# Mamba block with conditioned layer norm, selective scan and gated residual

A Trainium2 kernel in raw Bass, and a series of changes to it. Each change is traced through the code, then its result is given.

The batch is cut into groups of BG = 2 sequences and the inner channels into NC chunks of 128 partitions. `over_groups` unrolls the first two and last two groups in Python and runs the rest in a hardware loop, with each engine executing its own step per group and chunk. The tensor engine does the transposes, the projections and the sum over states. The scalar engine evaluates the Exp and Ln chains, the vector engine the convolution and the scan, gpsimd the gating products and the residual, and the sync engine the transfers. All order between engines comes from counting semaphores. Buffers such as `u` and `xdbl` alternate by group parity, `h` has four slots, and eight PSUM banks are shared out among the matmul outputs.

## The inputs

The reference program's inputs, by name, type and shape:

~~~text
x: float32 [64, 128, 512]
cond_2048: float32 [64, 1024]
L0_cond_ln_g: float32 [512]
L0_cond_ln_b: float32 [512]
L0_cond_ada_w: float32 [1536, 1024]
L0_cond_ada_b: float32 [1536]
L0_cond_in_proj_w: float32 [2048, 512]
L0_cond_conv_w: float32 [1024, 4]
L0_cond_conv_b: float32 [1024]
L0_cond_x_proj_w: float32 [96, 1024]
L0_cond_dt_proj_w: float32 [1024, 64]
L0_cond_dt_proj_b: float32 [1024]
L0_cond_A_log: float32 [1024, 16]
L0_cond_D_param: float32 [1024]
L0_cond_out_proj_w: float32 [512, 1024]
~~~

## The kernel

This version passes the check below.

~~~python
from contextlib import ExitStack
import concourse.bass as bass
from concourse import mybir
P = 128
def mamba_block(nc, x, c_t, ln_g, ln_b, ada_wt, ada_b_col, ada_b_gate, in_wt, conv_w, conv_b, xproj_wt, dt_wt,
                dt_b, a_log, d_param, out_wt, eye, out):
    F32 = mybir.dt.float32
    ACT = mybir.ActivationFunctionType
    ALU = mybir.AluOpType
    B, S, D = x.shape
    DI = in_wt.shape[1] // 2
    RB = xproj_wt.shape[2]
    R = dt_wt.shape[0]
    N = (RB - R) // 2
    TAPS = conv_w.shape[2]
    KC = c_t.shape[0]
    BG = 2
    G = B // BG
    T = BG * S
    KD = D // P
    NC = DI // P
    HN = N // 2
    U = HN * T
    NH = 4
    EPS = 1e-5
    SILU_LOW = -40.0
    SOFTPLUS_HIGH = 30.0
    FRONT = {0: (0, 1), 1: (2, 3), 2: (4, 5), 3: (6, 7)}
    bc_dram = nc.dram_tensor("bc_rows", (2, 2 * N, T), F32, kind="Internal").ap()
    gate_dram = nc.dram_tensor("gate_rows", (B, D), F32, kind="Internal").ap()
    x_g = x.rearrange("(g b) t d -> g t b d", b=BG)
    out_g = out.rearrange("(g b) t d -> g t b d", b=BG)
    ctx = ExitStack()
    with ctx:
        def sb(name, shape):
            return ctx.enter_context(nc.sbuf_tensor(name, shape, F32))
        def sem(name):
            return ctx.enter_context(nc.semaphore(name))
        w_in = sb("w_in", [P, KD, 2 * DI])
        w_out = sb("w_out", [P, NC, D])
        w_x = sb("w_x", [P, NC, RB])
        w_dt = sb("w_dt", [P, DI])
        a_neg = sb("a_neg", [P, NC, N])
        cw = sb("cw", [P, NC, TAPS])
        cb = sb("cb", [P, NC])
        dtb = sb("dtb", [P, NC])
        dpar = sb("dpar", [P, NC])
        lng = sb("lng", [P, KD])
        lnb = sb("lnb", [P, KD])
        adb = sb("adb", [P, 2 * KD])
        ident = sb("ident", [P, P])
        eps_t = sb("eps_t", [P, 1])
        mod_a = sb("mod_a", [P, KD, B])
        mod_b = sb("mod_b", [P, KD, B])
        x_ln = sb("x_ln", [P, BG, D])
        st6 = sb("st6", [P, BG, 6])
        mv = sb("mv", [P, BG, 2])
        rstd = sb("rstd", [P, BG])
        xn = sb("xn", [P, 2, KD, T])
        acc = sb("acc", [P, 2, T])
        sig_u = sb("sig_u", [P, 2, T])
        u = sb("u", [P, 2, NC, T])
        xdbl = sb("xdbl", [P, 2, T])
        b_bc = sb("b_bc", [P, N, T])
        c_bc = sb("c_bc", [P, N, T])
        sp = sb("sp", [P, T])
        dt = sb("dt", [P, 2, T])
        xdt = sb("xdt", [P, 2, T])
        z_c = sb("z_c", [P, 2, T])
        sig_z = sb("sig_z", [P, 2, T])
        dec = sb("dec", [P, 2, HN, BG, S])
        h = sb("h", [P, NH, U])
        x_res = sb("x_res", [P, BG, D])
        gate = sb("gate", [P, BG, D])
        og = sb("og", [P, BG, D])
        pb = [ctx.enter_context(nc.psum_tensor(f"pb{i}", [P, 512], F32)) for i in range(8)]
        ps_in = pb[0:2]
        ps_dt = pb[2][:, 0:T]
        ps_z = pb[3][:, 0:T]
        ps_y = pb[4:6]
        ps_o = pb[6:8]
        ps_x = pb[0]
        b_flat = b_bc[:, :, :].rearrange("p n t -> p (n t)")
        c_flat = c_bc[:, :, :].rearrange("p n t -> p (n t)")
        h_flat = h[:, :, :].rearrange("p a n -> p (a n)")
        dec_flat = dec[:, :, :, :, :].rearrange("p a n b t -> p (a n b t)")
        ada_w = [flat[:, j * 3 * D:(j + 1) * 3 * D]
                 for flat in (b_flat, h_flat, dec_flat) for j in range(flat.shape[1] // (3 * D))][0:KC]
        used = [0]
        def lend(rows, n):
            used[0] += n
            return c_flat[0:rows, used[0] - n:used[0]]
        cond, cond_s = lend(P, KC * B), lend(P, KC * B)
        gate_bias, gate_rows = lend(B, D), lend(B, D)
        mod_t = lend(P, KD * B).rearrange("p (k b) -> p k b", k=KD)
        s_cond = sem("cond_loaded")
        s_small = sem("small_loaded")
        s_ada = sem("ada_loaded")
        s_wts = sem("weights_loaded")
        s_gb = sem("gate_bias_loaded")
        s_zeroed = sem("zeroed")
        s_eps = sem("eps_ready")
        s_cmin = sem("cond_clamped")
        s_csig = sem("cond_sigmoid_part")
        s_csilu = sem("cond_silu")
        s_ada_mm = sem("ada_products")
        s_gate_row = sem("gate_row_ready")
        s_gate_st = sem("gate_rows_stored")
        s_adb1 = sem("scale_bias_plus_one")
        s_modt = sem("mod_b_part")
        s_mod = sem("mod_ready")
        s_aexp = sem("a_exp")
        s_aneg = sem("a_neg_ready")
        s_xl = sem("x_loaded")
        s_st = sem("stats_taken")
        s_var = sem("var_ready")
        s_lnv = sem("ln_var")
        s_rstd = sem("rstd_ready")
        s_xhat = sem("xhat_ready")
        s_tr = sem("xhat_transposed")
        s_xn = sem("xn_ready")
        s_xin = sem("in_proj_x")
        s_acc = sem("conv_started")
        s_tap = sem("conv_tap")
        s_conv = sem("conv_ready")
        s_sgu = sem("sigmoid_u_part")
        s_sigu = sem("sigmoid_u")
        s_u = sem("u_ready")
        s_xp = sem("x_proj")
        s_xd = sem("xdbl_ready")
        s_bcst = sem("bc_rows_stored")
        s_bl = [sem(f"b_loaded{k}") for k in range(2)]
        s_cl = [sem(f"c_loaded{k}") for k in range(2)]
        s_dtp = sem("dt_proj")
        s_q = sem("softplus_clamped")
        s_e = sem("softplus_exp")
        s_l = sem("softplus_log")
        s_dt = sem("dt_ready")
        s_xdt = sem("xdt_ready")
        s_dec = sem("decay_ready")
        s_dbu = sem("input_term_ready")
        s_scan = sem("states_ready")
        s_hc = sem("weighted_states_ready")
        s_y = sem("y_unit_summed")
        s_z = sem("in_proj_z")
        s_zc = sem("z_clamped")
        s_sgz = sem("sigmoid_z_part")
        s_sigz = sem("sigmoid_z")
        s_w = sem("silu_z")
        s_yd = sem("y_with_skip")
        s_yz = sem("gated_y_ready")
        s_gl = sem("gate_loaded")
        s_xrl = sem("x_res_loaded")
        s_oc = sem("out_proj_chunk")
        s_og = sem("gated_out")
        s_res = sem("result_ready")
        s_out = sem("result_stored")
        def need(eng, s, v):
            if not (isinstance(v, int) and v <= 0):
                eng.wait_ge(s, v)
        def exists(g):
            return not (isinstance(g, int) and g >= G)
        def later(g, c, k):
            return g + (c + k) // NC, (c + k) // NC, (c + k) % NC
        def over_groups(eng, step):
            for g in (0, 1):
                for c in range(NC):
                    step(g, g % 2, c)
            with eng.Fori(1, G // 2 - 1) as i:
                for half in (0, 1):
                    for c in range(NC):
                        step(2 * i + half, half, c)
            for g in (G - 2, G - 1):
                for c in range(NC):
                    step(g, g % 2, c)
        block = ctx.enter_context(nc.Block())
        @block.sync
        def _(eng):
            def load_x(g):
                eng.dma_start(x_ln[:, :, :], x_g[g]).then_inc(s_xl, 16)
            def store_bc(g, par):
                need(eng, s_xd, g + 1)
                eng.dma_start(bc_dram[par], xdbl[R:RB, par, :]).then_inc(s_bcst, 16)
                eng.wait_ge(s_bcst, 16 * (g + 1))
            def spread(dst, par, row, done):
                rows = bc_dram[par, row:row + HN, :].rearrange("n t -> (n t)")[None, :]
                eng.dma_start(dst.rearrange("p n t -> p (n t)"), rows.to_broadcast([P, U])).then_inc(done, 16)
            def load_b(par, k):
                spread(b_bc[:, k * HN:(k + 1) * HN, :], par, k * HN, s_bl[k])
            def load_c(par, k):
                spread(c_bc[:, k * HN:(k + 1) * HN, :], par, N + k * HN, s_cl[k])
            def load_out_operands(g):
                eng.dma_start(x_res[:, :, :], x_g[g]).then_inc(s_xrl, 16)
                rows = gate_g[g][None, :]
                eng.dma_start(gate[:, :, :].rearrange("p b d -> p (b d)"),
                              rows.to_broadcast([P, BG * D])).then_inc(s_gl, 16)
            def store_out(g):
                need(eng, s_res, BG * (g + 1))
                eng.dma_start(out_g[g], x_res[:, :, :]).then_inc(s_out, 16)
                need(eng, s_out, 16 * (g + 1))
            gate_g = gate_dram.rearrange("(g b) d -> g (b d)", b=BG)
            eng.dma_start(cond, c_t.rearrange("k p b -> p k b")).then_inc(s_cond, 16)
            load_x(0)
            small = [(ident[:, :], eye), (a_neg[:, :, :], a_log), (cw[:, :, :], conv_w), (cb[:, :], conv_b),
                     (dtb[:, :], dt_b), (dpar[:, :], d_param), (lng[:, :], ln_g), (lnb[:, :], ln_b),
                     (adb[:, :], ada_b_col), (w_x[:, :, :], xproj_wt.rearrange("k p r -> p k r")),
                     (w_dt[0:R, :], dt_wt)]
            assert len(small) == SMALL
            for dst, src in small:
                eng.dma_start(dst, src).then_inc(s_small, 16)
            eng.dma_start(gate_bias, ada_b_gate.to_broadcast([B, D])).then_inc(s_gb, 16)
            for k in range(KC):
                eng.dma_start(ada_w[k], ada_wt[k]).then_inc(s_ada, 16)
            eng.dma_start(w_in[:, :, :], in_wt.rearrange("(k p) e -> p k e", p=P)).then_inc(s_wts, 16)
            eng.dma_start(w_out[:, :, :], out_wt.rearrange("(k p) e -> p k e", p=P)).then_inc(s_wts, 16)
            eng.wait_ge(s_gate_row, 1)
            eng.dma_start(gate_dram, gate_rows).then_inc(s_gate_st, 16)
            eng.wait_ge(s_gate_st, 16)
            eng.wait_ge(s_mod, 2)
            eng.wait_ge(s_tr, KD)
            load_x(1)
            store_bc(0, 0)
            for k in range(2):
                load_b(0, k)
                load_c(0, k)
            load_out_operands(0)
            def step(g, par, c):
                if c == 0 and exists(g + 2):
                    need(eng, s_tr, KD * (g + 2))
                    load_x(g + 2)
                if c == 3 and not (isinstance(g, int) and g == 0):
                    store_out(g - 1)
                    need(eng, s_og, BG * g)
                    load_out_operands(g)
                if c == 6 and exists(g + 1):
                    store_bc(g + 1, 1 - par)
                if c == 7 and exists(g + 1):
                    for k in range(2):
                        need(eng, s_dbu, 2 * (NC * g + c) + k + 1)
                        load_b(1 - par, k)
                        need(eng, s_hc, 2 * (NC * g + c) + k + 1)
                        load_c(1 - par, k)
            over_groups(eng, step)
            store_out(G - 1)
        @block.tensor
        def _(pe):
            def transposes(g):
                need(pe, s_xhat, BG * (g + 1))
                need(pe, s_conv, NC * g)
                need(pe, s_xd, g)
                for k in range(KD):
                    for b in range(BG):
                        last = nc.tensor.transpose(ps_in[k // 2][:, (k % 2) * T + b * S:(k % 2) * T + (b + 1) * S],
                                                   x_ln[:, b, k * P:(k + 1) * P], ident[:, :])
                    last.then_inc(s_tr, 1)
            def in_proj_x(g, par, e):
                if e == 0:
                    need(pe, s_xn, BG * KD * (g + 1))
                if e >= 2:
                    need(pe, s_conv, NC * g + e - 1)
                for k in range(KD):
                    last = nc.tensor.matmul(ps_in[e % 2][:, 0:T], w_in[:, k, e * P:(e + 1) * P], xn[:, par, k, :],
                                            start=(k == 0), stop=(k == KD - 1))
                last.then_inc(s_xin, 1)
            def x_proj(g, par):
                need(pe, s_conv, NC * (g + 1))
                need(pe, s_u, NC * (g + 1))
                for e in range(NC):
                    last = nc.tensor.matmul(ps_x[0:RB, 0:T], w_x[:, e, :], u[:, par, e, :],
                                            start=(e == 0), stop=(e == NC - 1))
                last.then_inc(s_xp, 1)
            def dt_proj(g, par, c):
                if c == 0:
                    need(pe, s_xd, g + 1)
                need(pe, s_dt, NC * g + c)
                nc.tensor.matmul(ps_dt, w_dt[:, c * P:(c + 1) * P], xdbl[:, par, :],
                                 start=True, stop=True).then_inc(s_dtp, 1)
            def in_proj_z(g, par, c):
                need(pe, s_zc, NC * g + c)
                for k in range(KD):
                    last = nc.tensor.matmul(ps_z, w_in[:, k, DI + c * P:DI + (c + 1) * P], xn[:, par, k, :],
                                            start=(k == 0), stop=(k == KD - 1))
                last.then_inc(s_z, 1)
            def sum_states(g, c, k):
                need(pe, s_hc, 2 * (NC * g + c) + k + 1)
                if k == 0:
                    need(pe, s_yd, NC * g + c - 1)
                for n in range(HN):
                    last = nc.tensor.matmul(ps_y[c % 2][:, 0:T], ident[:, :],
                                            h[:, (2 * c + k) % NH, n * T:(n + 1) * T],
                                            start=(k == 0 and n == 0), stop=(k == 1 and n == HN - 1))
                last.then_inc(s_y, 1)
            def out_proj(g, par, c):
                need(pe, s_yz, NC * g + c + 1)
                if c == 0:
                    need(pe, s_og, BG * g)
                for b in range(BG):
                    last = nc.tensor.matmul(ps_o[b][:, 0:D], u[:, par, c, b * S:(b + 1) * S], w_out[:, c, :],
                                            start=(c == 0), stop=(c == NC - 1))
                last.then_inc(s_oc, 1)
            pe.wait_ge(s_csilu, 1)
            pe.wait_ge(s_ada, 16 * KC)
            for m in range(2 * KD):
                for k in range(KC):
                    last = nc.tensor.matmul(ps_in[0][:, m * B:(m + 1) * B], ada_w[k][:, m * P:(m + 1) * P],
                                            cond_s[:, k * B:(k + 1) * B], start=(k == 0), stop=(k == KC - 1))
            last.then_inc(s_ada_mm, 1)
            for k in range(KC):
                last = nc.tensor.matmul(ps_o[0][0:B, 0:D], cond_s[:, k * B:(k + 1) * B],
                                        ada_w[k][:, 2 * D:3 * D], start=(k == 0), stop=(k == KC - 1))
            last.then_inc(s_ada_mm, 1)
            pe.wait_ge(s_small, 16 * SMALL)
            pe.wait_ge(s_mod, 2)
            transposes(0)
            pe.wait_ge(s_wts, 32)
            for e in range(NC):
                in_proj_x(0, 0, e)
            x_proj(0, 0)
            pe.wait_ge(s_zeroed, 1)
            dt_proj(0, 0, 0)
            in_proj_z(0, 0, 0)
            transposes(1)
            dt_proj(0, 0, 1)
            pe.wait_ge(s_gate_row, 1)
            def step(g, par, c):
                if exists(g + 1):
                    if c == 5:
                        x_proj(g + 1, 1 - par)
                    for e in FRONT.get(c, ()):
                        in_proj_x(g + 1, 1 - par, e)
                g2, flip, c2 = later(g, c, 2)
                if exists(g2):
                    dt_proj(g2, par ^ flip, c2)
                sum_states(g, c, 0)
                g1, flip, c1 = later(g, c, 1)
                if exists(g1):
                    in_proj_z(g1, par ^ flip, c1)
                if c == 7 and exists(g + 2):
                    transposes(g + 2)
                if not (isinstance(g, int) and g == 0 and c < 2):
                    gm, flip, cm = later(g, c, -2)
                    out_proj(gm, par ^ (flip & 1), cm)
                sum_states(g, c, 1)
            over_groups(pe, step)
            for c in (NC - 2, NC - 1):
                out_proj(G - 1, 1, c)
        @block.scalar
        def _(act):
            def sigmoid(src, dst, part, done, count):
                nc.scalar.activation(dst, src, ACT.Exp, scale=-1.0).then_inc(part, 1)
                need(act, part, 2 * count + 1)
                nc.scalar.activation(dst, dst, ACT.Ln, bias=1.0).then_inc(part, 1)
                need(act, part, 2 * count + 2)
                nc.scalar.activation(dst, dst, ACT.Exp, scale=-1.0).then_inc(done, 1)
            def rstd_of(g):
                need(act, s_var, g + 1)
                nc.scalar.activation(rstd[:, :], mv[:, :, 1], ACT.Ln, bias=eps_t[:, 0:1]).then_inc(s_lnv, 1)
                need(act, s_lnv, g + 1)
                nc.scalar.activation(rstd[:, :], rstd[:, :], ACT.Exp, scale=-0.5).then_inc(s_rstd, 1)
            def modulate(g, par):
                need(act, s_z, NC * (g - 1))
                for k in range(KD):
                    need(act, s_tr, KD * g + k // 2 * 2 + 2)
                    for b in range(BG):
                        nc.scalar.activation(
                            xn[:, par, k, b * S:(b + 1) * S],
                            ps_in[k // 2][:, (k % 2) * T + b * S:(k % 2) * T + (b + 1) * S], ACT.Identity,
                            scale=mod_col(mod_a, k, g, b), bias=mod_col(mod_b, k, g, b)).then_inc(s_xn, 1)
            def mod_col(mod, k, g, b):
                return mod[:, k, bass.ds(g * BG + b, 1)]
            def start_conv(g, e):
                need(act, s_xin, NC * g + e + 1)
                need(act, s_u, NC * g + e - 1)
                nc.scalar.activation(acc[:, e % 2, :], ps_in[e % 2][:, 0:T], ACT.Identity,
                                     scale=cw[:, e, TAPS - 1:TAPS], bias=cb[:, e:e + 1]).then_inc(s_acc, 1)
            def sigmoid_u(g, e):
                need(act, s_conv, NC * g + e + 1)
                sigmoid(acc[:, e % 2, :], sig_u[:, e % 2, :], s_sgu, s_sigu, NC * g + e)
            def xdbl_out(g, par):
                need(act, s_xp, g + 1)
                need(act, s_bcst, 16 * (g - 1))
                need(act, s_dtp, NC * (g - 1))
                nc.scalar.activation(xdbl[0:RB, par, :], ps_x[0:RB, 0:T], ACT.Copy).then_inc(s_xd, 1)
            def softplus(g, c):
                s = NC * g + c
                need(act, s_q, s + 1)
                nc.scalar.activation(sp[:, :], sp[:, :], ACT.Exp).then_inc(s_e, 1)
                need(act, s_e, s + 1)
                nc.scalar.activation(sp[:, :], sp[:, :], ACT.Ln, bias=1.0).then_inc(s_l, 1)
            def decays(g, c, k):
                s = NC * g + c
                need(act, s_dt, s + 1)
                need(act, s_scan, 2 * s + k - 1)
                for n in range(HN):
                    last = nc.scalar.activation(
                        dec[:, k, n, :, 1:S], dt[:, c % 2, :].rearrange("p (b t) -> p b t", b=BG)[:, :, 1:S],
                        ACT.Exp, scale=a_neg[:, c, k * HN + n:k * HN + n + 1])
                last.then_inc(s_dec, 1)
            def sigmoid_of_z(g, c):
                s = NC * g + c
                need(act, s_zc, s + 1)
                need(act, s_yz, s - 1)
                sigmoid(z_c[:, c % 2, :], sig_z[:, c % 2, :], s_sgz, s_sigz, s)
            nc.scalar.preload_act_table_set("natural_log_exp_and_others")
            act.wait_ge(s_cmin, 1)
            sigmoid(cond, cond_s, s_csig, s_csig, 0)
            act.wait_ge(s_small, 16 * SMALL)
            nc.scalar.activation(a_neg[:, :, :], a_neg[:, :, :], ACT.Exp).then_inc(s_aexp, 1)
            act.wait_ge(s_aexp, 1)
            nc.scalar.activation(a_neg[:, :, :], a_neg[:, :, :], ACT.Copy, scale=-1.0).then_inc(s_aneg, 1)
            act.wait_ge(s_eps, 1)
            rstd_of(0)
            act.wait_ge(s_mod, 2)
            modulate(0, 0)
            for e in range(NC):
                start_conv(0, e)
                if e:
                    sigmoid_u(0, e - 1)
            sigmoid_u(0, NC - 1)
            xdbl_out(0, 0)
            rstd_of(1)
            softplus(0, 0)
            act.wait_ge(s_aneg, 1)
            act.wait_ge(s_zeroed, 1)
            decays(0, 0, 0)
            decays(0, 0, 1)
            def step(g, par, c):
                g1, flip, c1 = later(g, c, 1)
                if exists(g1):
                    softplus(g1, c1)
                conv = FRONT.get(c - 1, ()) if exists(g + 1) else ()
                for e in conv:
                    start_conv(g + 1, e)
                if exists(g1):
                    decays(g1, c1, 0)
                if c == 0 and exists(g + 1):
                    modulate(g + 1, 1 - par)
                for e in conv:
                    sigmoid_u(g + 1, e)
                if exists(g1):
                    decays(g1, c1, 1)
                sigmoid_of_z(g, c)
                if c == 6 and exists(g + 2):
                    rstd_of(g + 2)
                if c == 5 and exists(g + 1):
                    xdbl_out(g + 1, 1 - par)
            over_groups(act, step)
        @block.vector
        def _(dve):
            v = nc.vector
            def statistics(g):
                need(dve, s_xl, 16 * (g + 1))
                for b in range(BG):
                    last = v.bn_stats(st6[:, b, :], x_ln[:, b, :])
                last.then_inc(s_st, 1)
            def aggregate():
                for b in range(BG):
                    last = v.bn_aggr(mv[:, b, :], st6[:, b, :])
                last.then_inc(s_var, 1)
            def normalize(g):
                need(dve, s_var, g + 1)
                need(dve, s_rstd, g + 1)
                for b in range(BG):
                    v.tensor_scalar(x_ln[:, b, :], x_ln[:, b, :], mv[:, b, 0:1], rstd[:, b:b + 1],
                                    ALU.subtract, ALU.mult).then_inc(s_xhat, 1)
            def convolve(g, e):
                count = NC * g + e
                need(dve, s_acc, count + 1)
                src = ps_in[e % 2][:, 0:T].rearrange("p (b t) -> p b t", b=BG)
                dst = acc[:, e % 2, :].rearrange("p (b t) -> p b t", b=BG)
                for j in range(1, TAPS):
                    v.scalar_tensor_tensor(out=dst[:, :, j:S], in0=src[:, :, 0:S - j],
                                           scalar=cw[:, e, TAPS - 1 - j:TAPS - j], in1=dst[:, :, j:S],
                                           op0=ALU.mult, op1=ALU.add).then_inc(s_tap, 1)
                    need(dve, s_tap, (TAPS - 1) * count + j)
                v.tensor_scalar(acc[:, e % 2, :], acc[:, e % 2, :], SILU_LOW, None, ALU.max).then_inc(s_conv, 1)
            def clamp_dt(g, c):
                need(dve, s_dtp, NC * g + c + 1)
                need(dve, s_dt, NC * g + c)
                v.tensor_scalar(sp[:, :], ps_dt, dtb[:, c:c + 1], SOFTPLUS_HIGH,
                                ALU.add, ALU.min).then_inc(s_q, 1)
            def make_dt(g, c, par):
                s = NC * g + c
                need(dve, s_l, s + 1)
                need(dve, s_dec, 2 * s - 2)
                v.scalar_tensor_tensor(out=dt[:, c % 2, :], in0=ps_dt, scalar=dtb[:, c:c + 1], in1=sp[:, :],
                                       op0=ALU.add, op1=ALU.max).then_inc(s_dt, 1)
                need(dve, s_dt, s + 1)
                need(dve, s_u, s + 1)
                v.tensor_tensor(xdt[:, c % 2, :], dt[:, c % 2, :], u[:, par, c, :], ALU.mult).then_inc(s_xdt, 1)
            def scan_unit(g, c, k):
                s = NC * g + c
                unit = 2 * s + k
                hb = h[:, (2 * c + k) % NH, :]
                need(dve, s_xdt, s + 1)
                if c == 0:
                    need(dve, s_bl[k], 16 * (g + 1))
                need(dve, s_y, unit - NH + 1)
                v.tensor_tensor(hb.rearrange("p (n t) -> p n t", n=HN),
                                xdt[:, c % 2, :][:, None, :].to_broadcast([P, HN, T]),
                                b_bc[:, k * HN:(k + 1) * HN, :], ALU.mult).then_inc(s_dbu, 1)
                need(dve, s_dbu, unit + 1)
                need(dve, s_dec, unit + 1)
                v.tensor_tensor_scan(hb, dec[:, k, :, :, :].rearrange("p n b t -> p (n b t)"), hb, 0.0,
                                     ALU.mult, ALU.add).then_inc(s_scan, 1)
            def clamp_z(g, c):
                s = NC * g + c
                need(dve, s_z, s + 1)
                need(dve, s_w, s - 1)
                v.tensor_scalar(z_c[:, c % 2, :], ps_z, SILU_LOW, None, ALU.max).then_inc(s_zc, 1)
            def skip(g, c, par):
                s = NC * g + c
                need(dve, s_y, 2 * s + 2)
                v.scalar_tensor_tensor(out=u[:, par, c, :], in0=u[:, par, c, :], scalar=dpar[:, c:c + 1],
                                       in1=ps_y[c % 2][:, 0:T], op0=ALU.mult, op1=ALU.add).then_inc(s_yd, 1)
            def apply_gate(g):
                need(dve, s_gl, 16 * (g + 1))
                need(dve, s_oc, NC * (g + 1))
                for b in range(BG):
                    need(dve, s_res, BG * (g - 1) + b + 1)
                    v.tensor_tensor(og[:, b, :], gate[:, b, :], ps_o[b][:, 0:D], ALU.mult).then_inc(s_og, 1)
            v.memset(eps_t[:, :], EPS).then_inc(s_eps, 1)
            dve.wait_ge(s_cond, 16)
            v.tensor_scalar(cond, cond, SILU_LOW, None, ALU.max).then_inc(s_cmin, 1)
            v.memset(w_dt[R:P, :], 0.0)
            v.memset(xdbl[RB:P, :, :], 0.0)
            statistics(0)
            dve.wait_ge(s_st, 1)
            aggregate()
            dve.wait_ge(s_csig, 3)
            dve.wait_ge(s_cmin, 1)
            v.tensor_tensor(cond_s, cond_s, cond, ALU.mult).then_inc(s_csilu, 1)
            dve.wait_ge(s_small, 16 * SMALL)
            v.tensor_scalar(adb[:, KD:2 * KD], adb[:, KD:2 * KD], 1.0, None, ALU.add).then_inc(s_adb1, 1)
            normalize(0)
            dve.wait_ge(s_ada_mm, 1)
            dve.wait_ge(s_adb1, 1)
            for k in range(KD):
                scale = ps_in[0][:, (KD + k) * B:(KD + k + 1) * B]
                v.tensor_scalar(mod_t[:, k, :], scale, adb[:, KD + k:KD + k + 1], lnb[:, k:k + 1],
                                ALU.add, ALU.mult).then_inc(s_modt, 1)
                last = v.tensor_scalar(mod_a[:, k, :], scale, adb[:, KD + k:KD + k + 1], lng[:, k:k + 1],
                                       ALU.add, ALU.mult)
            last.then_inc(s_mod, 1)
            dve.wait_ge(s_modt, KD)
            for k in range(KD):
                last = v.scalar_tensor_tensor(out=mod_b[:, k, :], in0=ps_in[0][:, k * B:(k + 1) * B],
                                              scalar=adb[:, k:k + 1], in1=mod_t[:, k, :], op0=ALU.add, op1=ALU.add)
            last.then_inc(s_mod, 1)
            dve.wait_ge(s_ada_mm, 2)
            dve.wait_ge(s_gb, 16)
            v.tensor_tensor(gate_rows, gate_bias, ps_o[0][0:B, 0:D], ALU.add).then_inc(s_gate_row, 1)
            v.memset(dec_flat, 0.0).then_inc(s_zeroed, 1)
            for e in range(NC):
                convolve(0, e)
            statistics(1)
            dve.wait_ge(s_st, 2)
            aggregate()
            clamp_dt(0, 0)
            make_dt(0, 0, 0)
            normalize(1)
            def step(g, par, c):
                g1, flip, c1 = later(g, c, 1)
                if exists(g1):
                    clamp_dt(g1, c1)
                scan_unit(g, c, 0)
                if exists(g1):
                    make_dt(g1, c1, par ^ flip)
                if exists(g + 1):
                    for e in FRONT.get(c - 1, ()):
                        convolve(g + 1, e)
                if exists(g + 2) and c == 6:
                    statistics(g + 2)
                if exists(g + 2) and c == 7:
                    normalize(g + 2)
                if c == 2 and not (isinstance(g, int) and g == 0):
                    apply_gate(g - 1)
                scan_unit(g, c, 1)
                if c == 6 and exists(g + 2):
                    need(dve, s_st, g + 3)
                clamp_z(g, c)
                if c == 6 and exists(g + 2):
                    aggregate()
                if c:
                    skip(g, c - 1, par)
                elif not (isinstance(g, int) and g == 0):
                    skip(g - 1, NC - 1, 1 - par)
            over_groups(dve, step)
            skip(G - 1, NC - 1, 1)
            apply_gate(G - 1)
        @block.gpsimd
        def _(pool):
            def weight_states(g, c, k):
                unit = 2 * (NC * g + c) + k
                hb = h[:, (2 * c + k) % NH, :]
                if c == 0:
                    need(pool, s_cl[k], 16 * (g + 1))
                need(pool, s_scan, unit + 1)
                nc.gpsimd.tensor_tensor(hb, hb, c_bc[:, k * HN:(k + 1) * HN, :].rearrange("p n t -> p (n t)"),
                                        ALU.mult).then_inc(s_hc, 1)
            def make_u(g, par, e):
                need(pool, s_sigu, NC * g + e + 1)
                need(pool, s_oc, NC * (g - 2) + e + 1)
                nc.gpsimd.tensor_tensor(u[:, par, e, :], acc[:, e % 2, :], sig_u[:, e % 2, :],
                                        ALU.mult).then_inc(s_u, 1)
            def silu_z(g, c):
                need(pool, s_sigz, NC * g + c + 1)
                nc.gpsimd.tensor_tensor(sig_z[:, c % 2, :], sig_z[:, c % 2, :], z_c[:, c % 2, :],
                                        ALU.mult).then_inc(s_w, 1)
            def gate_y(g, par, c):
                s = NC * g + c
                need(pool, s_w, s + 1)
                need(pool, s_yd, s + 1)
                nc.gpsimd.tensor_tensor(u[:, par, c, :], u[:, par, c, :], sig_z[:, c % 2, :],
                                        ALU.mult).then_inc(s_yz, 1)
            def add_residual(g):
                need(pool, s_xrl, 16 * (g + 1))
                for b in range(BG):
                    need(pool, s_og, BG * g + b + 1)
                    nc.gpsimd.tensor_tensor(x_res[:, b, :], x_res[:, b, :], og[:, b, :],
                                            ALU.add).then_inc(s_res, 1)
            for e in range(NC):
                make_u(0, 0, e)
            def step(g, par, c):
                weight_states(g, c, 0)
                first = isinstance(g, int) and g == 0 and c == 0
                gp, flip, cp = later(g, c, -1)
                if not first:
                    silu_z(gp, cp)
                weight_states(g, c, 1)
                if exists(g + 1):
                    for e in FRONT.get(c - 1, ()):
                        make_u(g + 1, 1 - par, e)
                if not first:
                    gate_y(gp, par ^ (flip & 1), cp)
                if c == 3 and not (isinstance(g, int) and g == 0):
                    add_residual(g - 1)
            over_groups(pool, step)
            silu_z(G - 1, NC - 1)
            gate_y(G - 1, 1, NC - 1)
            add_residual(G - 1)
SMALL = 11
def columns(vector, parts):
    return vector.reshape(parts, P).T
def kernel(x, cond_2048, L0_cond_ln_g, L0_cond_ln_b, L0_cond_ada_w, L0_cond_ada_b, L0_cond_in_proj_w, L0_cond_conv_w,
           L0_cond_conv_b, L0_cond_x_proj_w, L0_cond_dt_proj_w, L0_cond_dt_proj_b, L0_cond_A_log, L0_cond_D_param,
           L0_cond_out_proj_w):
    import numpy as np
    import concourse.bacc as bacc
    from concourse.bass_utils import run_bass_kernel_spmd
    (x, cond, ln_g, ln_b, ada_w, ada_b, in_w, conv_w, conv_b, x_w, dt_w, dt_b, a_log, d_param, out_w) = [
        np.asarray(a) for a in
        (x, cond_2048, L0_cond_ln_g, L0_cond_ln_b, L0_cond_ada_w, L0_cond_ada_b, L0_cond_in_proj_w, L0_cond_conv_w,
         L0_cond_conv_b, L0_cond_x_proj_w, L0_cond_dt_proj_w, L0_cond_dt_proj_b, L0_cond_A_log, L0_cond_D_param,
         L0_cond_out_proj_w)]
    D, DI = x.shape[2], in_w.shape[0] // 2
    kd, nch, kc = D // P, DI // P, cond.shape[1] // P
    arrays = {
        "x": x,
        "c_t": cond.T.reshape(kc, P, cond.shape[0]),
        "ln_g": columns(ln_g, kd),
        "ln_b": columns(ln_b, kd),
        "ada_wt": ada_w.T.reshape(kc, P, 3 * D),
        "ada_b_col": columns(ada_b[0:2 * D], 2 * kd),
        "ada_b_gate": ada_b[2 * D:].reshape(1, D),
        "in_wt": in_w.T,
        "conv_w": conv_w.reshape(nch, P, -1).transpose(1, 0, 2),
        "conv_b": columns(conv_b, nch),
        "xproj_wt": x_w.T.reshape(nch, P, -1),
        "dt_wt": dt_w.T,
        "dt_b": columns(dt_b, nch),
        "a_log": a_log.reshape(nch, P, -1).transpose(1, 0, 2),
        "d_param": columns(d_param, nch),
        "out_wt": out_w.T,
        "eye": np.eye(P, dtype=np.float32),
    }
    arrays = {name: np.ascontiguousarray(a) for name, a in arrays.items()}
    nc = bacc.Bacc("TRN2", target_bir_lowering=False, num_devices=1)
    args = [nc.dram_tensor(name, a.shape, mybir.dt.from_np(a.dtype), kind="ExternalInput").ap()
            for name, a in arrays.items()]
    out = nc.dram_tensor("out", x.shape, mybir.dt.float32, kind="ExternalOutput").ap()
    mamba_block(nc, *args, out)
    got = run_bass_kernel_spmd(nc, [arrays], core_ids=[0])
    return got.results[0]["out"]
~~~

## The check

Each version is built for the chip and then run in the instruction-level simulator with its race detector on. The run must end, and the outputs must be finite and agree with the reference within bounds. A version can fail by a data race (a PSUM bank conflict among them), a semaphore race, a deadlock, NaN or inf, wrong values, a read of memory that it has not written, or a refusal by the build. The simulator fills memory that was never written with NaN and refuses most reads of bytes that still belong to an earlier tile.

## Change 1, to the kernel above

~~~diff
--- before.py
+++ after.py
@@ -75,11 +75,10 @@
         og = sb("og", [P, BG, D])
         pb = [ctx.enter_context(nc.psum_tensor(f"pb{i}", [P, 512], F32)) for i in range(8)]
         ps_in = pb[0:2]
-        ps_dt = pb[2][:, 0:T]
-        ps_z = pb[3][:, 0:T]
+        ps_x = pb[2]
+        ps_z, ps_dt = pb[3][:, 0:T], pb[3][:, T:2 * T]
         ps_y = pb[4:6]
         ps_o = pb[6:8]
-        ps_x = pb[0]
         b_flat = b_bc[:, :, :].rearrange("p n t -> p (n t)")
         c_flat = c_bc[:, :, :].rearrange("p n t -> p (n t)")
         h_flat = h[:, :, :].rearrange("p a n -> p (a n)")
@@ -247,7 +246,6 @@
             def transposes(g):
                 need(pe, s_xhat, BG * (g + 1))
                 need(pe, s_conv, NC * g)
-                need(pe, s_xd, g)
                 for k in range(KD):
                     for b in range(BG):
                         last = nc.tensor.transpose(ps_in[k // 2][:, (k % 2) * T + b * S:(k % 2) * T + (b + 1) * S],
@@ -262,13 +260,14 @@
                     last = nc.tensor.matmul(ps_in[e % 2][:, 0:T], w_in[:, k, e * P:(e + 1) * P], xn[:, par, k, :],
                                             start=(k == 0), stop=(k == KD - 1))
                 last.then_inc(s_xin, 1)
-            def x_proj(g, par):
-                need(pe, s_conv, NC * (g + 1))
-                need(pe, s_u, NC * (g + 1))
-                for e in range(NC):
-                    last = nc.tensor.matmul(ps_x[0:RB, 0:T], w_x[:, e, :], u[:, par, e, :],
-                                            start=(e == 0), stop=(e == NC - 1))
-                last.then_inc(s_xp, 1)
+            def x_proj(g, par, e):
+                need(pe, s_u, NC * g + e + 1)
+                if e == 0:
+                    need(pe, s_xd, g)
+                last = nc.tensor.matmul(ps_x[0:RB, 0:T], w_x[:, e, :], u[:, par, e, :],
+                                        start=(e == 0), stop=(e == NC - 1))
+                if e == NC - 1:
+                    last.then_inc(s_xp, 1)
             def dt_proj(g, par, c):
                 if c == 0:
                     need(pe, s_xd, g + 1)
@@ -290,14 +289,14 @@
                                             h[:, (2 * c + k) % NH, n * T:(n + 1) * T],
                                             start=(k == 0 and n == 0), stop=(k == 1 and n == HN - 1))
                 last.then_inc(s_y, 1)
-            def out_proj(g, par, c):
-                need(pe, s_yz, NC * g + c + 1)
-                if c == 0:
-                    need(pe, s_og, BG * g)
-                for b in range(BG):
-                    last = nc.tensor.matmul(ps_o[b][:, 0:D], u[:, par, c, b * S:(b + 1) * S], w_out[:, c, :],
-                                            start=(c == 0), stop=(c == NC - 1))
-                last.then_inc(s_oc, 1)
+            def out_proj(g, par):
+                need(pe, s_yz, NC * (g + 1))
+                need(pe, s_og, BG * g)
+                for c in range(NC):
+                    for b in range(BG):
+                        last = nc.tensor.matmul(ps_o[b][:, 0:D], u[:, par, c, b * S:(b + 1) * S], w_out[:, c, :],
+                                                start=(c == 0), stop=(c == NC - 1))
+                    last.then_inc(s_oc, 1)
             pe.wait_ge(s_csilu, 1)
             pe.wait_ge(s_ada, 16 * KC)
             for m in range(2 * KD):
@@ -315,7 +314,9 @@
             pe.wait_ge(s_wts, 32)
             for e in range(NC):
                 in_proj_x(0, 0, e)
-            x_proj(0, 0)
+                if e:
+                    x_proj(0, 0, e - 1)
+            x_proj(0, 0, NC - 1)
             pe.wait_ge(s_zeroed, 1)
             dt_proj(0, 0, 0)
             in_proj_z(0, 0, 0)
@@ -324,8 +325,8 @@
             pe.wait_ge(s_gate_row, 1)
             def step(g, par, c):
                 if exists(g + 1):
-                    if c == 5:
-                        x_proj(g + 1, 1 - par)
+                    for e in FRONT.get(c - 2, ()):
+                        x_proj(g + 1, 1 - par, e)
                     for e in FRONT.get(c, ()):
                         in_proj_x(g + 1, 1 - par, e)
                 g2, flip, c2 = later(g, c, 2)
@@ -337,13 +338,11 @@
                     in_proj_z(g1, par ^ flip, c1)
                 if c == 7 and exists(g + 2):
                     transposes(g + 2)
-                if not (isinstance(g, int) and g == 0 and c < 2):
-                    gm, flip, cm = later(g, c, -2)
-                    out_proj(gm, par ^ (flip & 1), cm)
                 sum_states(g, c, 1)
+                if c == 0 and not (isinstance(g, int) and g == 0):
+                    out_proj(g - 1, 1 - par)
             over_groups(pe, step)
-            for c in (NC - 2, NC - 1):
-                out_proj(G - 1, 1, c)
+            out_proj(G - 1, 1)
         @block.scalar
         def _(act):
             def sigmoid(src, dst, part, done, count):
@@ -360,7 +359,7 @@
             def modulate(g, par):
                 need(act, s_z, NC * (g - 1))
                 for k in range(KD):
-                    need(act, s_tr, KD * g + k // 2 * 2 + 2)
+                    need(act, s_tr, KD * g + k + 1)
                     for b in range(BG):
                         nc.scalar.activation(
                             xn[:, par, k, b * S:(b + 1) * S],
@@ -569,12 +568,11 @@
                 if exists(g + 1):
                     for e in FRONT.get(c - 1, ()):
                         convolve(g + 1, e)
-                if exists(g + 2) and c == 6:
-                    statistics(g + 2)
-                if exists(g + 2) and c == 7:
-                    normalize(g + 2)
-                if c == 2 and not (isinstance(g, int) and g == 0):
-                    apply_gate(g - 1)
+                if exists(g + 2):
+                    if c == 6:
+                        statistics(g + 2)
+                    if c == 7:
+                        normalize(g + 2)
                 scan_unit(g, c, 1)
                 if c == 6 and exists(g + 2):
                     need(dve, s_st, g + 3)
@@ -585,6 +583,8 @@
                     skip(g, c - 1, par)
                 elif not (isinstance(g, int) and g == 0):
                     skip(g - 1, NC - 1, 1 - par)
+                if c == 2 and not (isinstance(g, int) and g == 0):
+                    apply_gate(g - 1)
             over_groups(dve, step)
             skip(G - 1, NC - 1, 1)
             apply_gate(G - 1)
~~~

The change moves ps_x to pb[2], puts ps_dt beside ps_z in pb[3], projects x chunk by chunk, runs out_proj once per group, moves apply_gate later and shortens modulate's s_tr wait. Two things are to be checked: whether every cross-engine access to ps_z and ps_dt is ordered as sharing pb[3] demands, and whether modulate's read of ps_in[k // 2] is safe from transposes still bound for that bank.

`clamp_dt` reads `ps_dt` on the vector engine after `need(dve, s_dtp, NC * g + c + 1)` and waits for nothing from `in_proj_z`. The tensor engine issues `in_proj_z(0, 0, 0)` straight after `dt_proj(0, 0, 0)`, and its wait on `s_zc` has count 0. With both outputs in `pb[3]`, matmuls into `ps_z` can overlap that read, which is a fault. It lies behind `in_proj_x(0, 0, 0)`, whose `s_xn` wait needs all of `modulate(0, 0)`, so whatever breaks there is met first.

`transposes(0)` puts k = 0 and k = 1 side by side in `ps_in[0]` and increments `s_tr` once per k. `modulate(0, 0)` at k = 0 now waits for `KD * g + k + 1`, which is 1. That count covers the two transposes of k = 0, while the two of k = 1 may still be writing.

The Trainium skill's page "PSUM — Partial Sum Buffer" forbids two engines in one bank and quadrant at once, whatever the columns. No wait separates the scalar engine's read of `pb[0]` from the transposes of k = 1, so the two race.

Verdict: it fails with a data race.

Result: the version failed with a data race.

~~~text
PsumBankConflict: PSUM bank conflict (core 0): Activation READ(pb0) and the earlier PE WRITE(pb0) both use PSUM bank 0, partitions 0-31, and nothing orders them: the earlier instruction is PE instruction #76 and engine Activation is only synchronized with PE instructions through #74. Two engines may not access one 2048-byte PSUM bank within the same 32-partition quadrant at the same time, reads included and whether or not their bytes overlap (here partitions 0-127 on PE and 0-127 on Activation): the bank is one single-ported RAM per partition and the hardware does not arbitrate. On trn2 the NEFF runs to completion and NRT reports TRAINIUM_NC_ERROR_TYPE_PSUM_COLLISION (NRT_EXEC_COMPLETED_WITH_ERR, code 1004), a colliding read can return corrupted data and a colliding Activation or DVE write is mostly dropped; measured for every pairing of a PE write, an Activation read or write and a DVE read or write in one block, clean across quadrants and across banks. Order the two with a semaphore wait, or put them on different banks. (neuron-cc's scheduler fences such pairs, in a pass concourse does not run; Tile serializes the accesses to each PSUM bank.)
[cut]
~~~

## Change 2, to the kernel above

~~~diff
--- before.py
+++ after.py
@@ -154,7 +154,7 @@
         s_oc = sem("out_proj_chunk")
         s_og = sem("gated_out")
         s_res = sem("result_ready")
-        s_out = sem("result_stored")
+        s_st_out = [sem(f"result_stored{b}") for b in range(BG)]
         def need(eng, s, v):
             if not (isinstance(v, int) and v <= 0):
                 eng.wait_ge(s, v)
@@ -195,9 +195,11 @@
                 eng.dma_start(gate[:, :, :].rearrange("p b d -> p (b d)"),
                               rows.to_broadcast([P, BG * D])).then_inc(s_gl, 16)
             def store_out(g):
-                need(eng, s_res, BG * (g + 1))
-                eng.dma_start(out_g[g], x_res[:, :, :]).then_inc(s_out, 16)
-                need(eng, s_out, 16 * (g + 1))
+                for b in range(BG):
+                    need(eng, s_res, BG * g + b + 1)
+                    eng.dma_start(out_g[g][:, b, :], x_res[:, b, :]).then_inc(s_st_out[b], 16)
+                for b in range(BG):
+                    eng.wait_ge(s_st_out[b], 16 * (g + 1))
             gate_g = gate_dram.rearrange("(g b) d -> g (b d)", b=BG)
             eng.dma_start(cond, c_t.rearrange("k p b -> p k b")).then_inc(s_cond, 16)
             load_x(0)
~~~

The change splits store_out into one DMA per batch row b, each with its own s_st_out[b] semaphore in place of s_out. Two things are to be checked: whether s_res reaching BG * g + b + 1 means that add_residual has finished x_res[:, b, :], and whether both s_st_out waits finish before load_out_operands overwrites x_res.

`add_residual` is the only writer of `s_res`: it updates `x_res[:, b, :]` and adds 1, for b = 0 and then b = 1. A count of `BG * g + b + 1` is therefore 2g for the earlier groups plus b + 1 for this one. The Trainium skill's page "GPSIMD Engine Reference" states that an instruction completes only when all eight cores' writes have landed, and that each core finishes its share of one before starting the next. So the count means row b is final. The transfer of row 0 may overlap the update of row 1, but the bytes differ.

At c == 3 the sync engine runs `store_out(g - 1)`, the `s_og` wait, then `load_out_operands(g)`. Both `eng.wait_ge(s_st_out[b], 16 * (g + 1))` waits precede the load in that one program. Each semaphore receives 16 per group from a single transfer, and the next transfer on it is issued only after both waits. No count mixes two transfers in flight, so both rows have left `x_res` before it is overwritten. The `s_res` waits reach at most 2g + 2, the old value.

Verdict: it passes the check.

Result: the version passed the check.

## Change 3, to the kernel above

This one passes the check and is taken as given; a later change starts from it.

~~~diff
--- before.py
+++ after.py
@@ -158,6 +158,8 @@
         def need(eng, s, v):
             if not (isinstance(v, int) and v <= 0):
                 eng.wait_ge(s, v)
+        def more(g):
+            return min(g, G) if isinstance(g, int) else g
         def exists(g):
             return not (isinstance(g, int) and g >= G)
         def later(g, c, k):
~~~

## Change 4, to the kernel above

~~~diff
--- before.py
+++ after.py
@@ -75,11 +75,10 @@
         og = sb("og", [P, BG, D])
         pb = [ctx.enter_context(nc.psum_tensor(f"pb{i}", [P, 512], F32)) for i in range(8)]
         ps_in = pb[0:2]
-        ps_dt = pb[2][:, 0:T]
-        ps_z = pb[3][:, 0:T]
+        ps_x = pb[2]
+        ps_z, ps_dt = pb[3][:, 0:T], pb[3][:, T:2 * T]
         ps_y = pb[4:6]
         ps_o = pb[6:8]
-        ps_x = pb[0]
         b_flat = b_bc[:, :, :].rearrange("p n t -> p (n t)")
         c_flat = c_bc[:, :, :].rearrange("p n t -> p (n t)")
         h_flat = h[:, :, :].rearrange("p a n -> p (a n)")
@@ -247,7 +246,6 @@
             def transposes(g):
                 need(pe, s_xhat, BG * (g + 1))
                 need(pe, s_conv, NC * g)
-                need(pe, s_xd, g)
                 for k in range(KD):
                     for b in range(BG):
                         last = nc.tensor.transpose(ps_in[k // 2][:, (k % 2) * T + b * S:(k % 2) * T + (b + 1) * S],
@@ -262,13 +260,14 @@
                     last = nc.tensor.matmul(ps_in[e % 2][:, 0:T], w_in[:, k, e * P:(e + 1) * P], xn[:, par, k, :],
                                             start=(k == 0), stop=(k == KD - 1))
                 last.then_inc(s_xin, 1)
-            def x_proj(g, par):
-                need(pe, s_conv, NC * (g + 1))
-                need(pe, s_u, NC * (g + 1))
-                for e in range(NC):
-                    last = nc.tensor.matmul(ps_x[0:RB, 0:T], w_x[:, e, :], u[:, par, e, :],
-                                            start=(e == 0), stop=(e == NC - 1))
-                last.then_inc(s_xp, 1)
+            def x_proj(g, par, e):
+                need(pe, s_u, NC * g + e + 1)
+                if e == 0:
+                    need(pe, s_xd, g)
+                last = nc.tensor.matmul(ps_x[0:RB, 0:T], w_x[:, e, :], u[:, par, e, :],
+                                        start=(e == 0), stop=(e == NC - 1))
+                if e == NC - 1:
+                    last.then_inc(s_xp, 1)
             def dt_proj(g, par, c):
                 if c == 0:
                     need(pe, s_xd, g + 1)
@@ -290,14 +289,14 @@
                                             h[:, (2 * c + k) % NH, n * T:(n + 1) * T],
                                             start=(k == 0 and n == 0), stop=(k == 1 and n == HN - 1))
                 last.then_inc(s_y, 1)
-            def out_proj(g, par, c):
-                need(pe, s_yz, NC * g + c + 1)
-                if c == 0:
-                    need(pe, s_og, BG * g)
-                for b in range(BG):
-                    last = nc.tensor.matmul(ps_o[b][:, 0:D], u[:, par, c, b * S:(b + 1) * S], w_out[:, c, :],
-                                            start=(c == 0), stop=(c == NC - 1))
-                last.then_inc(s_oc, 1)
+            def out_proj(g, par):
+                need(pe, s_yz, NC * (g + 1))
+                need(pe, s_og, BG * g)
+                for c in range(NC):
+                    for b in range(BG):
+                        last = nc.tensor.matmul(ps_o[b][:, 0:D], u[:, par, c, b * S:(b + 1) * S], w_out[:, c, :],
+                                                start=(c == 0), stop=(c == NC - 1))
+                    last.then_inc(s_oc, 1)
             pe.wait_ge(s_csilu, 1)
             pe.wait_ge(s_ada, 16 * KC)
             for m in range(2 * KD):
@@ -315,7 +314,9 @@
             pe.wait_ge(s_wts, 32)
             for e in range(NC):
                 in_proj_x(0, 0, e)
-            x_proj(0, 0)
+                if e:
+                    x_proj(0, 0, e - 1)
+            x_proj(0, 0, NC - 1)
             pe.wait_ge(s_zeroed, 1)
             dt_proj(0, 0, 0)
             in_proj_z(0, 0, 0)
@@ -324,8 +325,8 @@
             pe.wait_ge(s_gate_row, 1)
             def step(g, par, c):
                 if exists(g + 1):
-                    if c == 5:
-                        x_proj(g + 1, 1 - par)
+                    for e in FRONT.get(c - 2, ()):
+                        x_proj(g + 1, 1 - par, e)
                     for e in FRONT.get(c, ()):
                         in_proj_x(g + 1, 1 - par, e)
                 g2, flip, c2 = later(g, c, 2)
@@ -337,13 +338,11 @@
                     in_proj_z(g1, par ^ flip, c1)
                 if c == 7 and exists(g + 2):
                     transposes(g + 2)
-                if not (isinstance(g, int) and g == 0 and c < 2):
-                    gm, flip, cm = later(g, c, -2)
-                    out_proj(gm, par ^ (flip & 1), cm)
                 sum_states(g, c, 1)
+                if c == 0 and not (isinstance(g, int) and g == 0):
+                    out_proj(g - 1, 1 - par)
             over_groups(pe, step)
-            for c in (NC - 2, NC - 1):
-                out_proj(G - 1, 1, c)
+            out_proj(G - 1, 1)
         @block.scalar
         def _(act):
             def sigmoid(src, dst, part, done, count):
@@ -569,12 +568,11 @@
                 if exists(g + 1):
                     for e in FRONT.get(c - 1, ()):
                         convolve(g + 1, e)
-                if exists(g + 2) and c == 6:
-                    statistics(g + 2)
-                if exists(g + 2) and c == 7:
-                    normalize(g + 2)
-                if c == 2 and not (isinstance(g, int) and g == 0):
-                    apply_gate(g - 1)
+                if exists(g + 2):
+                    if c == 6:
+                        statistics(g + 2)
+                    if c == 7:
+                        normalize(g + 2)
                 scan_unit(g, c, 1)
                 if c == 6 and exists(g + 2):
                     need(dve, s_st, g + 3)
@@ -585,6 +583,8 @@
                     skip(g, c - 1, par)
                 elif not (isinstance(g, int) and g == 0):
                     skip(g - 1, NC - 1, 1 - par)
+                if c == 2 and not (isinstance(g, int) and g == 0):
+                    apply_gate(g - 1)
             over_groups(dve, step)
             skip(G - 1, NC - 1, 1)
             apply_gate(G - 1)
~~~

The change moves ps_x to pb[2], puts ps_dt beside ps_z in pb[3], issues x_proj chunk by chunk, runs out_proj once per group and moves apply_gate to the end of its step. Two things are to be checked: whether every cross-engine access to ps_z and ps_dt is ordered as sharing pb[3] demands, and whether x_proj's s_u and s_xd waits cover its reads of u and its reuse of ps_x.

`ps_z` is `pb[3][:, 0:T]` and `ps_dt` is `pb[3][:, T:2 * T]`. In the prologue the tensor engine issues `dt_proj(0, 0, 0)`, which raises `s_dtp` to 1, and then `in_proj_z(0, 0, 0)`, whose wait on `s_zc` has count 0 and is not emitted. `clamp_dt(0, 0)` on the vector engine waits for `s_dtp` at 1 and reads `ps_dt`. That count says nothing about the KD matmuls that follow into `ps_z`. The Trainium skill's page "PSUM — Partial Sum Buffer" counts a matmul write and a vector read in one bank and quadrant as a collision even on disjoint columns. No semaphore orders this pair: `clamp_dt` never waits on `s_z`, and `in_proj_z` does not wait for it.

`x_proj` reads chunk e of `u` after `s_u` reaches `NC * g + e + 1`, which counts `make_u` up to that chunk. Its output has `pb[2]` alone, and chunk 0 waits for `s_xd` at g, so `xdbl_out` has read every earlier group. Both of those waits suffice.

The read in `clamp_dt(0, 0)` therefore races with `in_proj_z(0, 0, 0)` in `pb[3]`.

Verdict: it fails with a data race.

Result: the version failed with a data race.

~~~text
PsumBankConflict: PSUM bank conflict (core 0): DVE READ(pb3) and the earlier PE WRITE(pb3) both use PSUM bank 3, partitions 0-31, and nothing orders them: the earlier instruction is PE instruction #125 and engine DVE is only synchronized with PE instructions through #121. Two engines may not access one 2048-byte PSUM bank within the same 32-partition quadrant at the same time, reads included and whether or not their bytes overlap (here partitions 0-127 on PE and 0-127 on DVE): the bank is one single-ported RAM per partition and the hardware does not arbitrate. On trn2 the NEFF runs to completion and NRT reports TRAINIUM_NC_ERROR_TYPE_PSUM_COLLISION (NRT_EXEC_COMPLETED_WITH_ERR, code 1004), a colliding read can return corrupted data and a colliding Activation or DVE write is mostly dropped; measured for every pairing of a PE write, an Activation read or write and a DVE read or write in one block, clean across quadrants and across banks. Order the two with a semaphore wait, or put them on different banks. (neuron-cc's scheduler fences such pairs, in a pass concourse does not run; Tile serializes the accesses to each PSUM bank.)
[cut]
~~~

## Change 5, on top of change 3

~~~diff
--- before.py
+++ after.py
@@ -79,7 +79,7 @@
         ps_z = pb[3][:, 0:T]
         ps_y = pb[4:6]
         ps_o = pb[6:8]
-        ps_x = pb[0]
+        ps_x = pb[7]
         b_flat = b_bc[:, :, :].rearrange("p n t -> p (n t)")
         c_flat = c_bc[:, :, :].rearrange("p n t -> p (n t)")
         h_flat = h[:, :, :].rearrange("p a n -> p (a n)")
@@ -249,7 +249,6 @@
             def transposes(g):
                 need(pe, s_xhat, BG * (g + 1))
                 need(pe, s_conv, NC * g)
-                need(pe, s_xd, g)
                 for k in range(KD):
                     for b in range(BG):
                         last = nc.tensor.transpose(ps_in[k // 2][:, (k % 2) * T + b * S:(k % 2) * T + (b + 1) * S],
@@ -264,13 +263,14 @@
                     last = nc.tensor.matmul(ps_in[e % 2][:, 0:T], w_in[:, k, e * P:(e + 1) * P], xn[:, par, k, :],
                                             start=(k == 0), stop=(k == KD - 1))
                 last.then_inc(s_xin, 1)
-            def x_proj(g, par):
-                need(pe, s_conv, NC * (g + 1))
-                need(pe, s_u, NC * (g + 1))
-                for e in range(NC):
-                    last = nc.tensor.matmul(ps_x[0:RB, 0:T], w_x[:, e, :], u[:, par, e, :],
-                                            start=(e == 0), stop=(e == NC - 1))
-                last.then_inc(s_xp, 1)
+            def x_proj(g, par, e):
+                need(pe, s_u, NC * g + e + 1)
+                if e == 0:
+                    need(pe, s_og, BG * (g - 1))
+                last = nc.tensor.matmul(ps_x[0:RB, 0:T], w_x[:, e, :], u[:, par, e, :],
+                                        start=(e == 0), stop=(e == NC - 1))
+                if e == NC - 1:
+                    last.then_inc(s_xp, 1)
             def dt_proj(g, par, c):
                 if c == 0:
                     need(pe, s_xd, g + 1)
@@ -292,14 +292,14 @@
                                             h[:, (2 * c + k) % NH, n * T:(n + 1) * T],
                                             start=(k == 0 and n == 0), stop=(k == 1 and n == HN - 1))
                 last.then_inc(s_y, 1)
-            def out_proj(g, par, c):
-                need(pe, s_yz, NC * g + c + 1)
-                if c == 0:
-                    need(pe, s_og, BG * g)
-                for b in range(BG):
-                    last = nc.tensor.matmul(ps_o[b][:, 0:D], u[:, par, c, b * S:(b + 1) * S], w_out[:, c, :],
-                                            start=(c == 0), stop=(c == NC - 1))
-                last.then_inc(s_oc, 1)
+            def out_proj(g, par):
+                need(pe, s_yz, NC * (g + 1))
+                need(pe, s_og, BG * g)
+                for c in range(NC):
+                    for b in range(BG):
+                        last = nc.tensor.matmul(ps_o[b][:, 0:D], u[:, par, c, b * S:(b + 1) * S], w_out[:, c, :],
+                                                start=(c == 0), stop=(c == NC - 1))
+                    last.then_inc(s_oc, 1)
             pe.wait_ge(s_csilu, 1)
             pe.wait_ge(s_ada, 16 * KC)
             for m in range(2 * KD):
@@ -317,7 +317,9 @@
             pe.wait_ge(s_wts, 32)
             for e in range(NC):
                 in_proj_x(0, 0, e)
-            x_proj(0, 0)
+                if e:
+                    x_proj(0, 0, e - 1)
+            x_proj(0, 0, NC - 1)
             pe.wait_ge(s_zeroed, 1)
             dt_proj(0, 0, 0)
             in_proj_z(0, 0, 0)
@@ -326,8 +328,8 @@
             pe.wait_ge(s_gate_row, 1)
             def step(g, par, c):
                 if exists(g + 1):
-                    if c == 5:
-                        x_proj(g + 1, 1 - par)
+                    for e in FRONT.get(c - 2, ()):
+                        x_proj(g + 1, 1 - par, e)
                     for e in FRONT.get(c, ()):
                         in_proj_x(g + 1, 1 - par, e)
                 g2, flip, c2 = later(g, c, 2)
@@ -339,13 +341,11 @@
                     in_proj_z(g1, par ^ flip, c1)
                 if c == 7 and exists(g + 2):
                     transposes(g + 2)
-                if not (isinstance(g, int) and g == 0 and c < 2):
-                    gm, flip, cm = later(g, c, -2)
-                    out_proj(gm, par ^ (flip & 1), cm)
                 sum_states(g, c, 1)
+                if c == 0 and not (isinstance(g, int) and g == 0):
+                    out_proj(g - 1, 1 - par)
             over_groups(pe, step)
-            for c in (NC - 2, NC - 1):
-                out_proj(G - 1, 1, c)
+            out_proj(G - 1, 1)
         @block.scalar
         def _(act):
             def sigmoid(src, dst, part, done, count):
~~~

The change moves ps_x to pb[7], which is also ps_o[1], issues x_proj chunk by chunk behind an s_og wait, drops the s_xd wait in transposes and runs out_proj once per group. Two things are to be checked: whether xdbl_out has read ps_x before out_proj next writes pb[7], and whether x_proj's s_og wait covers apply_gate's last read of ps_o[1] and can always be met.

`x_proj` for group g + 1 is issued in step g at c = 2 to 5, through `FRONT.get(c - 2, ())`, and its last chunk closes the accumulation and increments `s_xp`. `xdbl_out` then reads `ps_x` and raises `s_xd` to g + 2. At c = 6 the tensor engine reaches `dt_proj` for chunk 0 of group g + 1, which waits for exactly that count. `out_proj(g, par)` stands later in the same program, in step g + 1 at c = 0, so the read of `pb[7]` is over before it writes. `transposes` touches only `pb[0]` and `pb[1]`, whose readers `s_conv` covers.

Chunk 0 of group g + 1 waits for `s_og` at 2g. `apply_gate` adds 2 per group, so this covers `apply_gate(g - 1)`, the reader of the latest `out_proj`. For groups 0 and 1 the count is not positive.

`apply_gate(g - 1)` sits in vector step g at c = 2. From the tensor engine that path needs `out_proj(g - 1)`, `sum_states` of chunk 0 and `in_proj_z` of chunk 1, issued at c = 0, and `dt_proj` chunk 3 and `in_proj_x` chunks 2 and 3, issued at c = 1. All precede the wait at c = 2, so it is met.

Verdict: it passes the check.

Result: the version passed the check.

## Change 6, on top of change 5

~~~diff
--- before.py
+++ after.py
@@ -295,6 +295,7 @@
             def out_proj(g, par):
                 need(pe, s_yz, NC * (g + 1))
                 need(pe, s_og, BG * g)
+                need(pe, s_xd, more(g + 2))
                 for c in range(NC):
                     for b in range(BG):
                         last = nc.tensor.matmul(ps_o[b][:, 0:D], u[:, par, c, b * S:(b + 1) * S], w_out[:, c, :],
@@ -571,12 +572,11 @@
                 if exists(g + 1):
                     for e in FRONT.get(c - 1, ()):
                         convolve(g + 1, e)
-                if exists(g + 2) and c == 6:
-                    statistics(g + 2)
-                if exists(g + 2) and c == 7:
-                    normalize(g + 2)
-                if c == 2 and not (isinstance(g, int) and g == 0):
-                    apply_gate(g - 1)
+                if exists(g + 2):
+                    if c == 6:
+                        statistics(g + 2)
+                    if c == 7:
+                        normalize(g + 2)
                 scan_unit(g, c, 1)
                 if c == 6 and exists(g + 2):
                     need(dve, s_st, g + 3)
@@ -587,6 +587,8 @@
                     skip(g, c - 1, par)
                 elif not (isinstance(g, int) and g == 0):
                     skip(g - 1, NC - 1, 1 - par)
+                if c == 2 and not (isinstance(g, int) and g == 0):
+                    apply_gate(g - 1)
             over_groups(dve, step)
             skip(G - 1, NC - 1, 1)
             apply_gate(G - 1)
~~~

The change makes out_proj also wait for s_xd to reach more(g + 2) and moves apply_gate to the end of the vector engine's step at c == 2. Two things are to be checked: whether x_proj's s_og wait can be met without the later apply_gate depending on work queued behind that wait, and whether s_xd can reach more(g + 2) at every out_proj call, the last included.

In step g at c = 2 the tensor engine starts with `x_proj` for group g + 1, whose first chunk waits for `s_og` at 2g, the second increment of `apply_gate(g - 1)`. That call now follows `scan_unit(g, 2, 1)`, `clamp_z(g, 2)` and `skip(g, 1, par)`. With NC = 8 the scan needs `s_y` at 16g + 2, from `sum_states(g, 0, 1)`. The clamp needs `s_z` at 8g + 3, from `in_proj_z` for chunk 2, issued at c = 1. The skip needs `s_y` at 16g + 4, from `sum_states(g, 1, 1)`, the end of c = 1. `apply_gate` itself needs `s_oc` at 8g, from `out_proj(g - 1, 1 - par)` at c = 0. All of this is issued ahead of the wait, so no circle forms.

`out_proj(g - 1, 1 - par)` in step g asks for `s_xd` at g + 1. `dt_proj` for chunk 0 of group g already waited for that value in step g - 1 at c = 6. In the hardware loop `more` returns the expression unchanged, and it peaks at G - 2. The final `out_proj(G - 1, 1)` asks for `min(G + 1, G)`, which is G; `xdbl_out` runs once for each of the G groups, so that count is reached too.

Verdict: it passes the check.

Result: the version passed the check.
